# Per-digit excess path taken for every input, with one more tensor-engine wait in its GRU tile loop

A Trainium2 kernel in raw Bass, reviewed for correctness before it was run.

## The reference

~~~python
import numpy as np
import jax
import jax.numpy as jnp
def _softmax(x, axis=-1):
    return jax.nn.softmax(x, axis=axis)
def _gelu(x):
    return jax.nn.gelu(x, approximate=True)
def _silu(x):
    return jax.nn.silu(x)
def _sigmoid(x):
    return jax.nn.sigmoid(x)
def _layernorm(x, axis=-1, eps=1e-05):
    m = jnp.mean(x, axis=axis, keepdims=True)
    v = jnp.var(x, axis=axis, keepdims=True)
    return (x - m) / jnp.sqrt(v + eps)
def _scatter_add(tgt, idx, src, axis=0):
    return tgt.at[idx].add(src)
def _segment_sum(src, seg, n):
    return jax.ops.segment_sum(src, seg, n)
kernel_name = 'mk_gnn_preln_d2_gnn_r16_e65abf'
def setup_inputs(seed: int=0):
    np.random.seed(seed)
    _w = jnp.asarray
    def _rec_inputs():
        import jax
        import jax.numpy as jnp
        _gk = jax.random.key(seed)
        x = -0.000202 + 1 * jax.random.normal(jax.random.fold_in(_gk, 1), (3125, 128), jnp.float32)
        _s = jax.random.randint(jax.random.fold_in(_gk, 2), (50000,), 0, 3125, jnp.int32)
        _d = jax.random.randint(jax.random.fold_in(_gk, 3), (50000,), 0, 3125, jnp.int32)
        _loop = jnp.arange(3125, dtype=jnp.int32)
        src = jnp.concatenate([_s, _d, _loop])
        dst = jnp.concatenate([_d, _s, _loop])
        _o = jnp.argsort(dst, stable=True)
        src = src[_o]
        dst = dst[_o]
        edge_type_4 = jax.random.randint(jax.random.fold_in(_gk, 14), (103125,), 0, 4, jnp.int32)
        return (x, src, dst, edge_type_4)
    x, src, dst, edge_type_4 = _rec_inputs()
    def _L0_gnn_setup():
        import jax, jax.numpy as jnp
        import numpy as np
        N_NODES = 3125
        N_EDGES = 37500
        IN_DIM = 128
        HOP_NUM = 10
        ALPHA = 0.1
        key = jax.random.key(seed)
        k_h, k_d, k_r, k_src, k_dst = jax.random.split(key, 5)
        h = jax.random.normal(k_h, (N_NODES, IN_DIM), dtype=jnp.float32)
        d = jax.random.uniform(k_d, (N_NODES,), dtype=jnp.float32)
        layer_reg = jax.random.uniform(k_r, (HOP_NUM,), dtype=jnp.float32)
        src = jax.random.randint(k_src, (N_EDGES,), 0, N_NODES, dtype=jnp.int64)
        dst = jax.random.randint(k_dst, (N_EDGES,), 0, N_NODES, dtype=jnp.int64)
        return {'h': h, 'd': d, 'layer_reg': layer_reg, 'src': src, 'dst': dst}
    _L0_gnn_all = _L0_gnn_setup()
    _L0_gnn_in = {k: v for k, v in _L0_gnn_all.items() if k in ('layer_reg',)}
    del _L0_gnn_all
    def _L1_gnn_setup():
        import jax, jax.numpy as jnp
        import numpy as np
        N_NODES = 3125
        N_EDGES = 37500
        DIM = 128
        N_EDGE_TYPES = 4
        N_STEPS = 4
        def _gru_cell(x, h, w_ih, w_hh, b_ih, b_hh):
            gi = x @ w_ih.T + b_ih
            gh = h @ w_hh.T + b_hh
            i_r, i_z, i_n = jnp.split(gi, 3, axis=-1)
            h_r, h_z, h_n = jnp.split(gh, 3, axis=-1)
            r = jax.nn.sigmoid(i_r + h_r)
            z = jax.nn.sigmoid(i_z + h_z)
            n = jnp.tanh(i_n + r * h_n)
            return (1.0 - z) * n + z * h
        def _step(embedding, src, dst, etype, W_msg, b_msg, w_ih, w_hh, b_ih, b_hh):
            n = embedding.shape[0]
            m = (embedding @ W_msg.T + b_msg).reshape(n, N_EDGE_TYPES, DIM)
            q = m[src, etype]
            r = jax.ops.segment_sum(q, dst, num_segments=n)
            return _gru_cell(r, embedding, w_ih, w_hh, b_ih, b_hh)
        key = jax.random.key(seed)
        ks = jax.random.split(key, 9)
        bound = 1.0 / np.sqrt(DIM)
        return {'embedding': jax.random.normal(ks[0], (N_NODES, DIM), dtype=jnp.float32), 'edge_uv': jax.random.randint(ks[1], (2, N_EDGES), 0, N_NODES, dtype=jnp.int64), 'edge_type': jax.random.randint(ks[2], (N_EDGES,), 0, N_EDGE_TYPES, dtype=jnp.int64), 'W_msg': jax.random.uniform(ks[3], (DIM * N_EDGE_TYPES, DIM), jnp.float32, -bound, bound), 'b_msg': jax.random.uniform(ks[4], (DIM * N_EDGE_TYPES,), jnp.float32, -bound, bound), 'w_ih': jax.random.uniform(ks[5], (3 * DIM, DIM), jnp.float32, -bound, bound), 'w_hh': jax.random.uniform(ks[6], (3 * DIM, DIM), jnp.float32, -bound, bound), 'b_ih': jax.random.uniform(ks[7], (3 * DIM,), jnp.float32, -bound, bound), 'b_hh': jax.random.uniform(ks[8], (3 * DIM,), jnp.float32, -bound, bound)}
    _L1_gnn_all = _L1_gnn_setup()
    _L1_gnn_in = {k: v for k, v in _L1_gnn_all.items() if k in ('W_msg', 'b_msg', 'w_ih', 'w_hh', 'b_ih', 'b_hh')}
    del _L1_gnn_all
    return {'x': x, 'src': src, 'dst': dst, 'edge_type_4': edge_type_4, 'L0_gnn_layer_reg': _L0_gnn_in['layer_reg'], 'L1_gnn_W_msg': _L1_gnn_in['W_msg'], 'L1_gnn_b_msg': _L1_gnn_in['b_msg'], 'L1_gnn_w_ih': _L1_gnn_in['w_ih'], 'L1_gnn_w_hh': _L1_gnn_in['w_hh'], 'L1_gnn_b_ih': _L1_gnn_in['b_ih'], 'L1_gnn_b_hh': _L1_gnn_in['b_hh']}
def reference(x, src, dst, edge_type_4, L0_gnn_layer_reg, L1_gnn_W_msg, L1_gnn_b_msg, L1_gnn_w_ih, L1_gnn_w_hh, L1_gnn_b_ih, L1_gnn_b_hh):
    import jax
    import jax.numpy as jnp
    def _L0_gnn_ref(h, d, layer_reg, src, dst):
        import jax, jax.numpy as jnp
        import numpy as np
        N_NODES = 3125
        N_EDGES = 37500
        IN_DIM = 128
        HOP_NUM = 10
        ALPHA = 0.1
        e = d[dst] * d[src]
        feat = h
        for i in range(HOP_NUM):
            msg = feat[src] * e[:, None]
            agg = jax.ops.segment_sum(msg, dst, num_segments=N_NODES)
            feat_p = agg * (1.0 - ALPHA) + ALPHA * h
            r = layer_reg[i]
            feat = feat_p * r + (1.0 - r) * feat
        return feat
    def _L1_gnn_ref(embedding, edge_uv, edge_type, W_msg, b_msg, w_ih, w_hh, b_ih, b_hh):
        import jax, jax.numpy as jnp
        import numpy as np
        N_NODES = 3125
        N_EDGES = 37500
        DIM = 128
        N_EDGE_TYPES = 4
        N_STEPS = 4
        def _gru_cell(x, h, w_ih, w_hh, b_ih, b_hh):
            gi = x @ w_ih.T + b_ih
            gh = h @ w_hh.T + b_hh
            i_r, i_z, i_n = jnp.split(gi, 3, axis=-1)
            h_r, h_z, h_n = jnp.split(gh, 3, axis=-1)
            r = jax.nn.sigmoid(i_r + h_r)
            z = jax.nn.sigmoid(i_z + h_z)
            n = jnp.tanh(i_n + r * h_n)
            return (1.0 - z) * n + z * h
        def _step(embedding, src, dst, etype, W_msg, b_msg, w_ih, w_hh, b_ih, b_hh):
            n = embedding.shape[0]
            m = (embedding @ W_msg.T + b_msg).reshape(n, N_EDGE_TYPES, DIM)
            q = m[src, etype]
            r = jax.ops.segment_sum(q, dst, num_segments=n)
            return _gru_cell(r, embedding, w_ih, w_hh, b_ih, b_hh)
        src, dst = (edge_uv[0], edge_uv[1])
        for _ in range(N_STEPS):
            embedding = _step(embedding, src, dst, edge_type, W_msg, b_msg, w_ih, w_hh, b_ih, b_hh)
        return embedding
    edge_index = jnp.stack([src, dst])
    deg = jnp.maximum(jax.ops.segment_sum(jnp.ones(dst.shape, jnp.float32), dst, num_segments=3125), 1.0)
    deg_isqrt = deg ** (-0.5)
    h = jnp.maximum(_layernorm(x, axis=-1), 0.0)
    x = x + _L0_gnn_ref(h, deg_isqrt, L0_gnn_layer_reg, src, dst)
    h = jnp.maximum(_layernorm(x, axis=-1), 0.0)
    x = x + _L1_gnn_ref(h, edge_index, edge_type_4, L1_gnn_W_msg, L1_gnn_b_msg, L1_gnn_w_ih, L1_gnn_w_hh, L1_gnn_b_ih, L1_gnn_b_hh)
    return x
_drawn_inputs = setup_inputs
def setup_inputs(seed=0):
    import zlib
    import numpy as np
    out = dict(_drawn_inputs(seed))
    spreads = {}
    factors = {}
    for name, (base, spread) in spreads.items():
        noise = np.random.default_rng([zlib.crc32(name.encode()), seed]).standard_normal(out[name].shape)
        drawn = base * np.exp(spread * noise) if base else spread * noise
        out[name] = jnp.asarray(drawn.astype(out[name].dtype))
    for name, factor in factors.items():
        out[name] = (out[name] * factor).astype(out[name].dtype)
    return out
~~~

## The kernel before

This version passed the check below.

Parts that the change does not touch are left out, as marked.

~~~python
from contextlib import ExitStack
import numpy as np
import concourse.bass as bass
from concourse import mybir
DT = mybir.dt
F32, F16, F8, I32, U8 = DT.float32, DT.float16, DT.float8e4, DT.int32, DT.uint8
ALU = mybir.AluOpType
ACT = mybir.ActivationFunctionType
AX = mybir.AxisListType
ds = bass.ds
N = 3125
E = 103125
F = 128
TILES = 25
Q = N // TILES
CH = 125
NCH = E // CH
ROWS = 75
PER = NCH // ROWS
W = 8
QB = Q + 1
PAD = NCH + W + 7
CA = TILES * TILES
TYPES = 4
HOPS = 10
STEPS = 4
ALPHA = 0.1
EPS = 1e-5
ONE = 1024
UNIT = 512.0
BOUND = 11.4
MAGIC = 12582912.0
SIZES = [4, 4, 4, 4, 3, 3, 3]
START = [sum(SIZES[:k]) for k in range(7)]
BLOCKS = len(SIZES)
BLOCK_OF = [k for k, n in enumerate(SIZES) for _ in range(n)]
RING = 5
PS0 = 12
DIGITS = 5
LOADS = (TYPES + 1) * DIGITS
BIG = CA * 128
TILE_BYTES = TILES * 128
LO, MANY, LOWBITS = 0, QB, 0x03030303
# ... lines 44 to 56 left out
def build(nc, x, src, dst, edge_type, layer_reg, w_msg, b_msg, w_ih, w_hh, b_ih, b_hh, out):
    scr_mm = nc.dram_tensor("chunk_minmax", (2, NCH), F32).ap()
    scr_win = nc.dram_tensor("windows", (2, QB), I32).ap()
    packed_dram = nc.dram_tensor("packed_counts", (128, BIG), U8).ap()
    x2_dram = nc.dram_tensor("x_after_hops", (Q, TILES * F), F32).ap()
    digits_dram = nc.dram_tensor("digit_counts", (LOADS, 128, BIG), U8).ap()
    ctx = ExitStack()
    with ctx:
        def sb(name, shape, dt, where=None):
            return (where or ctx).enter_context(nc.sbuf_tensor(name, shape, dt))
        def sem(name):
            return ctx.enter_context(nc.semaphore(name))
# ... lines 69 to 103 left out
        windows = sb("windows_row", [1, 2 * QB], I32)
        flag = sb("flag", [1, 1], I32)
        scrap = sb("scrap", [128, 1], I32)
        ones16 = sb("ones16", [128, 128], F16)
# ... lines 108 to 171 left out
        ps = ctx.enter_context(nc.psum_tensor("ps", [128, 8, 512], F32))
# ... lines 173 to 186 left out
        s_ps_free, s_flagq = sem("pair_free"), sem("excess_noted")
        s_built, s_flag, s_flagp, s_flagi = sem("counts_built"), sem("excess_reduced"), sem("excess_summed"), sem("flag_made")
        s_packed = sem("packed_stored")
        s_deg, s_degd = sem("degrees_summed"), sem("degrees_made")
# ... lines 191 to 200 left out
        s_ld, s_sacc, s_epi = sem("tile_loaded"), sem("tile_summed"), sem("tile_finished")
        s_ld_m, s_sacc_m, s_epi_m = sem("typed_tile_loaded"), sem("typed_tile_summed"), sem("embedding_tile_made")
        s_x2b, s_otr, s_res, s_out = sem("x2_back"), sem("embedding_back"), sem("result_made"), sem("out_stored")
        block = ctx.enter_context(nc.Block())
# ... lines 205 to 207 left out
        def _(sp):
# ... lines 209 to 220 left out
            for k in range(5):
                sp.dma_start(packed_dram[:, k * BIG // 5:(k + 1) * BIG // 5],
                             big2[:, k * BIG // 5:(k + 1) * BIG // 5]).then_inc(s_packed, 16)
            sp.wait_ge(s_flagi, 1)
            over_any = sp.value_load(flag[0:1, 0:1], min_val=0, max_val=1)
            sp.wait_ge(s_packed, 80)
            sp.dma_start(x_again[0:Q, :, :].rearrange("p c f -> p (c f)"), x_v).then_inc(s_xa, 16)
# ... lines 228 to 246 left out
        def _(pool):
# ... lines 248 to 273 left out
            with pool.Fori(0, QB // 2) as i:
                stage(2 * i, 2 * i, 0)
                stage(2 * i + 1, 2 * i + 1, 1)
            pool.wait_ge(s_flagi, 1)
            with pool.If(pool.value_load(flag[0:1, 0:1], min_val=0, max_val=1) > 0):
                with pool.Fori(0, LOADS) as load:
                    with pool.Fori(0, QB // 2) as i:
# ... lines 281 to 300 left out
        def _(act):
# ... lines 302 to 334 left out
            with act.Fori(0, QB // 2) as i:
                evacuate(2 * i, 0)
                evacuate(2 * i + 1, 1)
            act.wait_ge(s_flagi, 1)
            over_any = act.value_load(flag[0:1, 0:1], min_val=0, max_val=1)
            with act.If(over_any > 0):
                act.wait_ge(s_tables, 1)
# ... lines 342 to 354 left out
            def high(s):
                for a in range(TILES):
                    act.wait_ge(s_mfull, TILES * s + a + 2)
                    act.activation(m_parts[0:Q, a, 0, :], m_full[0:Q, a % 2, :], ACT.Copy).then_inc(s_hi, 1)
            def update(turn, n, bank):
                act.activation(r_t[:, bank, 0:n], ps[:, bank, 0:n], ACT.Copy, scale=mscale[:, 1:2]).then_inc(s_rt, 1)
                act.wait_ge(s_grz, turn + 1)
                act.activation(gate_r[:, 0:n], ps[:, 2, 0:n], ACT.Sigmoid, bias=bias_rz[:, 0:1]).then_inc(s_sig, 1)
                act.activation(gate_z[:, 0:n], ps[:, 3, 0:n], ACT.Sigmoid, bias=bias_rz[:, 1:2]).then_inc(s_sig, 1)
                act.wait_ge(s_ct, turn + 2)
                act.activation(cand[:, 0:n], cand_t[:, 0:n], ACT.Tanh, bias=bias_ih[:, 2:3]).then_inc(s_tanh, 1)
            with act.If(over_any > 0):
# ... lines 367 to 378 left out
        def _(pe):
# ... lines 380 to 418 left out
                        pe.matmul(second, hot_place[0:CH, W, :], hot_pair[0:CH, W, 512 - PS0:CA],
                                  start=False, stop=False, skip_group_check=True).then_inc(s_more_used, 1)
            extras = pe.alloc_register("extras_seen")
            pe.reg_mov(extras, 0)
            pe.sem_inc(s_hot_used, W)
            with pe.Fori(0, QB // 2) as i:
                count(2 * i, 2 * i, 0)
                count(2 * i + 1, 2 * i + 1, 1)
            pe.wait_ge(s_flag, 1)
            pe.matmul(ps[0:1, 5, 32:33], over1[:, 0:1], onesf[:, 0:1], start=True, stop=True).then_inc(s_flagp, 1)
            pe.wait_ge(s_flagi, 1)
            over_any = pe.value_load(flag[0:1, 0:1], min_val=0, max_val=1)
            def tile_sum(turn, rhs, bank):
                pe.wait_ge(s_epi, turn + 1)
                wait_alone(s_ld, 16 * DIGITS * (turn + 1))
                for d in range(DIGITS):
                    for a in range(TILES):
                        last = pe.matmul(bank, tile_f8[0:Q, d, a, :], rhs(a), start=d == 0 and a == 0,
                                         stop=d == DIGITS - 1 and a == TILES - 1)
                last.then_inc(s_sacc, 1)
            with pe.If(over_any > 0):
                with pe.Fori(0, LOADS) as load:
                    with pe.Fori(0, QB // 2) as i:
                        for b in range(2):
                            count(QB * (load + 1) + 2 * i + b, 2 * i + b, b)
                pe.sem_inc(s_sacc, 1)
                pe.sem_inc(s_sacc_m, 1)
                with pe.Fori(0, TILES) as c:
                    tile_sum(c, lambda a: ones16[0:Q, 0:1], ps[:, 0, 0:1])
            with pe.If(over_any < 1):
                pe.wait_ge(s_built, 1)
                for c in range(TILES):
                    for a in range(TILES):
                        last = pe.matmul(ps[:, 6, c:c + 1], tot_f8[0:Q, c, a, :], ones16[0:Q, 0:1],
                                         start=a == 0, stop=a == TILES - 1, skip_group_check=True)
                last.then_inc(s_deg, 1)
            def both(parts, a):
                return parts[0:Q, a, :, :].rearrange("p h f -> p (h f)")
            with pe.If(over_any > 0):
                pe.wait_ge(s_parts, TILES)
                with pe.Fori(0, HOPS // 2) as i:
                    for par, parts in enumerate((parts0, parts1)):
                        with pe.Fori(0, TILES) as c:
                            tile_sum(TILES * (2 * i + par + 1) + c, lambda a: both(parts, a), ps[:, 0, 0:2 * F])
            ready = {0: TILES - 3, TILES - 3: TILES - 2, TILES - 2: TILES - 1, TILES - 1: TILES}
            with pe.If(over_any < 1):
                with pe.Fori(0, HOPS // 2) as i:
                    for n in range(2 * TILES):
                        par, c = divmod(n, TILES)
                        wait_alone(s_ring, 2 * TILES * i + n + 1)
                        for a in range(TILES):
                            if c == 0 and a in ready:
                                wait_alone(s_parts, 2 * TILES * i + par * TILES + ready[a])
                            last = pe.matmul(ps[:, n % RING, 0:2 * F], tot_f8[0:Q, c, a, :],
                                             both((parts0, parts1)[par], a), start=a == 0, stop=a == TILES - 1)
                        last.then_inc(s_acc, 1)
            for k in range(BLOCKS):
                pe.wait_ge(s_nrm, START[k] + SIZES[k])
                for j in range(SIZES[k]):
                    last = pe.transpose(ps[:, k, j * Q:(j + 1) * Q], normed[0:Q, START[k] + j, :], ident[0:Q, 0:Q])
                last.then_inc(s_ntr, 1)
            pe.wait_ge(s_emb, BLOCKS)
            def message(s, a):
                pe.wait_ge(s_mfull, TILES * s + max(a, 1))
                pe.matmul(ps[0:Q, 6 + a % 2, :], emb[:, a, :], wt_msg[:, :], start=True, stop=True).then_inc(s_m, 1)
            def gates(turn, n, bank, e):
                r = r_t[:, bank, 0:n]
                pe.wait_ge(s_rt, turn + 2)
                pe.wait_ge(s_sig, 2 * turn + 1)
                pe.wait_ge(s_ct, turn + 1)
                for j in range(2):
                    pe.matmul(ps[:, 2 + j, 0:n], wt_ih[:, j * F:(j + 1) * F], r, start=True, stop=False)
                    last = pe.matmul(ps[:, 2 + j, 0:n], wt_hh[:, j * F:(j + 1) * F], e, start=False, stop=True)
                last.then_inc(s_grz, 1)
                pe.matmul(ps[:, 4, 0:n], wt_ih[:, 2 * F:3 * F], r, start=True, stop=True)
                pe.matmul(ps[:, 5, 0:n], wt_hh[:, 2 * F:3 * F], e, start=True, stop=True).then_inc(s_gn, 1)
            with pe.If(over_any > 0):
                with pe.Fori(0, STEPS) as s:
                    pe.wait_ge(s_epi_m, TILES * s + 1)
                    for a in range(TILES):
                        message(s, a)
                    wait_alone(s_mp, TILES * s + TILES + 1)
                    with pe.Fori(0, TILES) as c:
                        turn = TILES * s + c
                        pe.wait_ge(s_rt, turn + 1)
                        wait_alone(s_ld_m, 16 * TYPES * DIGITS * (turn + 1))
                        for t in range(TYPES):
                            for d in range(DIGITS):
                                for a in range(TILES):
                                    for h in range(2):
                                        last = pe.matmul(ps[:, 0, 0:Q], m_parts[0:Q, a, h, t * F:(t + 1) * F],
                                                         tile_f8[0:Q, t * DIGITS + d, a, 0:Q],
                                                         start=t == 0 and d == 0 and a == 0 and h == 0,
                                                         stop=t == TYPES - 1 and d == DIGITS - 1 and a == TILES - 1 and h == 1)
                        last.then_inc(s_sacc_m, 1)
                        gates(turn, Q, 0, emb[:, ds(c, 1), :].rearrange("p c q -> p (c q)"))
                pe.wait_ge(s_epi_m, TILES * STEPS + 1)
            with pe.If(over_any < 1):
                with pe.Fori(0, STEPS) as s:
                    def message_when_ready(a):
                        pe.wait_ge(s_emb, BLOCKS * s + BLOCK_OF[a] + 1)
                        message(s, a)
                    def gather(k, ts, a):
                        for t in ts:
                            for h in range(2):
                                last = pe.matmul(ps[:, k % 2, 0:SIZES[k] * Q], m_parts[0:Q, a, h, t * F:(t + 1) * F],
                                                 slots_f8[0:Q, t % 2, 0:SIZES[k], a, 0:Q],
                                                 start=a == 0 and t == 0 and h == 0,
                                                 stop=a == TILES - 1 and t == TYPES - 1 and h == 1)
                            if a == TILES - 1:
                                last.then_inc(s_slot_free, 1)
                    def block_gates(k):
                        gates(BLOCKS * s + k, SIZES[k] * Q, k % 2, emb[:, START[k]:START[k] + SIZES[k], :])
                    for k in range(BLOCKS):
                        used = TYPES * (BLOCKS * s + k)
                        if k == 0:
                            message_when_ready(0)
                            message_when_ready(1)
                            pe.wait_ge(s_rt, BLOCKS * s + 1)
                            pe.wait_ge(s_slot, used + 2)
                            for a in range(TILES):
                                if a + 2 < TILES:
                                    message_when_ready(a + 2)
                                wait_alone(s_mp, TILES * s + a + 2)
                                gather(k, (0, 1), a)
                            rest = (2, 3)
                        else:
                            pe.wait_ge(s_rt, BLOCKS * s + k)
                            rest = (0, 1, 2, 3)
                        for t in rest:
                            wait_alone(s_slot, used + t + 1)
                            for a in range(TILES):
                                gather(k, (t,), a)
                            if t == 0:
                                block_gates(k - 1)
                    block_gates(BLOCKS - 1)
                pe.wait_ge(s_emb, BLOCKS * (STEPS + 1))
            for k in range(BLOCKS):
                for j in range(SIZES[k]):
                    last = pe.transpose(ps[0:Q, k, j * F:(j + 1) * F], emb[:, START[k] + j, :], ident[:, :])
                last.then_inc(s_otr, 1)
        @block.vector
        def _(dve):
            steps, steps_g = Chain(dve, s_dve), Chain(dve, s_dve_g)
            def step(ins):
                steps(ins)
            TS, STT, TT = dve.tensor_scalar, dve.scalar_tensor_tensor, dve.tensor_tensor
            def rsqrt(value, plus, to, n):
                TS(rs[0:Q, 0, :], value, plus, None, ALU.add).then_inc(s_sq, 1)
                dve.wait_ge(s_sqr, n)
                step(dve.reciprocal(rs[0:Q, 2, :], rs[0:Q, 1, :]))
                step(TT(rs[0:Q, 3, :], rs[0:Q, 2, :], rs[0:Q, 2, :], ALU.mult))
                step(TT(rs[0:Q, 3, :], rs[0:Q, 3, :], rs[0:Q, 0, :], ALU.mult))
                step(TS(rs[0:Q, 3, :], rs[0:Q, 3, :], -0.5, 1.5, ALU.mult, ALU.add))
                step(TT(to, rs[0:Q, 3, :], rs[0:Q, 2, :], ALU.mult))
            dve.memset(tab[:, 0, :], -1e6)
            step(dve.memset(tab[:, 1:3, :], 0.0))
            dve.wait_ge(s_edges, 48)
            for j in range(3):
                last = dve.tensor_copy(edge_f[0:ROWS, j, :], edge_i[0:ROWS, j, :])
            step(last)
            by_chunk = edge_f[0:ROWS, 0, :].rearrange("p (k e) -> p k e", k=PER)
            dve.tensor_reduce(mm[0:ROWS, 0, :], by_chunk, AX.X, ALU.min)
            dve.tensor_reduce(mm[0:ROWS, 1, :], by_chunk, AX.X, ALU.max).then_inc(s_mm, 1)
            target, source, kind = (edge_f[0:ROWS, j, :] for j in range(3))
            key, place, weight = (edge_p[0:ROWS, j, :] for j in range(3))
            tmp = edge_t[0:ROWS, :]
            step(TS(place, source, -float(TILES // 2), 1.0 / TILES, ALU.add, ALU.mult))
            step(TS(place, place, MAGIC, -MAGIC, ALU.add, ALU.add))
            step(STT(out=tmp, in0=place, scalar=-float(TILES), in1=source, op0=ALU.mult, op1=ALU.add))
            STT(out=key, in0=target, scalar=float(TILES), in1=tmp, op0=ALU.mult, op1=ALU.add).then_inc(s_key, 2)
            step(TS(weight, kind, 1.0, 3.0, ALU.is_ge, ALU.mult))
            for t in (2, 3):
                step(TS(tmp, kind, float(t), 3.0 * 4 ** (t - 1), ALU.is_ge, ALU.mult))
                step(TT(weight, weight, tmp, ALU.add))
            TS(weight, weight, ONE + 1.0, None, ALU.add).then_inc(s_key, 1)
            for j in range(3):
                dve.wait_ge(s_tr, j + 1)
                to = tab[0:CH, j, 0:NCH].rearrange("e (p k) -> e k p", k=PER)
                for half, (lo, hi) in enumerate(((0, 6), (6, PER))):
                    last = dve.tensor_copy(to[:, lo:hi, :], ps[0:CH, j % 2 * 2 + half, 0:(hi - lo) * ROWS]
                                           .rearrange("e (k p) -> e k p", p=ROWS))
                last.then_inc(s_trc, 1)
            dve.wait_ge(s_mm_in, 16)
            dve.wait_ge(s_const, 10)
            step(TS(q25[:, 1:2], q25[:, 0:1], float(TILES - 1), None, ALU.add))
            h0, h1 = hit[0:QB, 0, :], hit[0:QB, 1, :]
            step(TS(h0, mmb[0:QB, 0, :], q25[0:QB, 1:2], None, ALU.is_le))
            step(STT(out=h1, in0=mmb[0:QB, 1, :], scalar=q25[0:QB, 0:1], in1=h0, op0=ALU.is_ge, op1=ALU.mult))
            step(STT(out=h0, in0=chunk[0:QB, :], scalar=1.0, in1=h1, op0=ALU.add, op1=ALU.mult))
            step(dve.tensor_reduce(lohi[0:QB, 1:2], h0, AX.X, ALU.max))
# ... lines 610 to 637 left out
            magnitude(grow[:, 1, :], anchor[:, 0:HOPS], BOUND)
            step(dve.memset(bnd[:, 0:1], BOUND))
            for h in range(HOPS):
                step(STT(out=bnd[:, h + 1:h + 2], in0=bnd[:, h:h + 1], scalar=grow[:, 0, h:h + 1],
                         in1=grow[:, 1, h:h + 1], op0=ALU.mult, op1=ALU.add))
            def powers(value, exponent, power, inverse):
                step(TS(exponent, value.bitcast(I32), 23, None, ALU.logical_shift_right))
                step(TS(exponent, exponent, -1.0, 268.0, ALU.mult, ALU.add))
                step(TS(exponent, exponent, 1.0, 253.0, ALU.max, ALU.min))
                step(TS(power, exponent, 23, None, ALU.logical_shift_left))
                step(TS(exponent, exponent, -1.0, 254.0, ALU.mult, ALU.add))
                step(TS(inverse, exponent, 23, None, ALU.logical_shift_left))
            powers(bnd[:, :], expo[:, :], scale[:, :], unscale[:, :])
            step(TS(gain[:, :], reg[:, 0:HOPS], (1.0 - ALPHA) * UNIT, None, ALU.mult))
            step(TT(gain[:, :], gain[:, :], unscale[:, 0:HOPS].bitcast(F32), ALU.mult))
            dve.wait_ge(s_raw, 48)
            step(dve.tensor_reduce(mbound[:, 0:4], w_raw[:, 0:4, :], AX.X, ALU.add, apply_absolute_value=True))
            magnitude(bias_nat[:, :], bias_nat[:, :], 1.0)
            step(STT(out=mbound[:, 0:4], in0=mbound[:, 0:4], scalar=BOUND * 1.001, in1=bias_nat[:, :],
                     op0=ALU.mult, op1=ALU.add))
            dve.tensor_reduce(mbound[:, 5:6], mbound[:, 0:4], AX.X, ALU.max).then_inc(s_bnd, 1)
            dve.wait_ge(s_bndr, 1)
            powers(mbound[:, 6:7], mexp[:, 0:1], mscale[:, 0:1].bitcast(I32), mexp[:, 1:2])
            step(TS(mscale[:, 1:2], mexp[:, 1:2].bitcast(F32), UNIT, None, ALU.mult))
            dve.wait_ge(s_wtr, 1)
            TS(wt_msg[:, :], ps[:, 6, :], mscale[:, 0:1], None, ALU.mult)
            TS(bias_msg[:, :], bias_msg[:, :], mscale[:, 0:1], None, ALU.mult)
            dve.tensor_copy(wt_ih[:, :], ps[:, 7, 0:3 * F])
            dve.tensor_copy(wt_hh[:, 0:F], ps[:, 7, 3 * F:4 * F])
            dve.tensor_copy(wt_hh[:, F:3 * F], ps[:, 5, 0:2 * F])
            step(TT(bias_rz[:, :], bias_ih[:, 0:2], bias_hh[:, 0:2], ALU.add))
            for m in (big1, big2):
                last = dve.memset(m[:, :].bitcast(DT.uint16).rearrange("p (n q) -> p n q", q=64)[:, :, 63:64], 0)
            step(last)
            dve.sem_inc(s_prep, 1)
            dve.sem_inc(s_ps_free, 2)
            dve.sem_inc(s_hot, 2 * W)
            dve.wait_ge(s_win_in, 16)
            made = dve.alloc_register("extras_made")
            dve.reg_mov(made, 0)
            made_g = dve.alloc_register("extras_made_by_type")
            dve.reg_mov(made_g, 0)
            dve.sem_inc(s_more_used, 1)
            dve.sem_inc(s_mfull, 1)
            dve.sem_inc(s_mp, 1)
            dve.sem_inc(s_ct, 1)
            def onehots(n, q, b, m=None):
                many = dve.value_load(windows[0:1, ds(q + MANY, 1)], min_val=0, max_val=NCH)
                dve.wait_ge(s_wst, n + 1)
                if m is not None:
                    weights = win[0:CH, b, 2, :]
                    steps_g(TS(weights, weights, want[0:CH, ds(m, 1)], every[0:CH, ds(m, 1)], ALU.is_equal, ALU.max))
                for w in range(W):
                    dve.wait_ge(s_hot_used, W * n + w + 1)
                    TS(hot_place[0:CH, w, :], iota_place[0:CH, :], win[0:CH, b, 1, w:w + 1], None, ALU.is_equal)
                    TS(hot_pair[0:CH, w, :], iota_pair[0:CH, :], win[0:CH, b, 0, w:w + 1],
                       win[0:CH, b, 2, w:w + 1], ALU.is_equal, ALU.mult).then_inc(s_hot, 1)
                with dve.If(many > 0):
                    lo = dve.value_load(windows[0:1, ds(q, 1)], min_val=0, max_val=NCH - 1)
                    with dve.Fori(0, many) as j:
                        dve.reg_add(made, made, 1)
                        dve.wait_ge(s_more_used, dve.snap(made))
                        col = nc.s_assert_within(lo + j + W, 0, PAD - 1)
                        TS(win_x[0:CH, 0:1], tab[0:CH, 0, ds(col, 1)], q_off[0:CH, ds(q, 1)], None, ALU.subtract)
                        dve.tensor_copy(win_x[0:CH, 1:3], tab[0:CH, 1:3, ds(col, 1)].rearrange("p j o -> p (j o)"))\
                           .then_inc(s_xs, 1)
                        dve.wait_ge(s_xs, dve.snap(made))
                        if m is not None:
                            TS(win_x[0:CH, 2:3], win_x[0:CH, 2:3], want[0:CH, ds(m, 1)], every[0:CH, ds(m, 1)],
                               ALU.is_equal, ALU.max).then_inc(s_xs_g, 1)
                            dve.reg_add(made_g, made_g, 1)
                            dve.wait_ge(s_xs_g, dve.snap(made_g))
                        TS(hot_place[0:CH, W, :], iota_place[0:CH, :], win_x[0:CH, 1:2], None, ALU.is_equal)
                        TS(hot_pair[0:CH, W, :], iota_pair[0:CH, :], win_x[0:CH, 0:1], win_x[0:CH, 2:3],
                           ALU.is_equal, ALU.mult).then_inc(s_more, 1)
            def pack(q, b):
                dve.wait_ge(s_flagq, q + 3)
                by_q = [m[:, :].rearrange("p (n q) -> p n q", q=128)[:, :, ds(q, 1)].rearrange("p n q -> p (n q)")
                        for m in (big1, big2)]
                return STT(out=by_q[1], in0=by_q[0], scalar=-float(ONE), in1=pairs[b], op0=ALU.mult, op1=ALU.add)\
                    .then_inc(s_ps_free, 1)
            onehots(0, 0, 0)
            with dve.Fori(0, QB // 2 - 1) as i:
                onehots(2 * i + 1, 2 * i + 1, 1)
                pack(2 * i, 0)
                onehots(2 * i + 2, 2 * i + 2, 0)
                pack(2 * i + 1, 1)
            onehots(QB - 1, QB - 1, 1)
            pack(QB - 2, 0)
            pack(QB - 1, 1)
            dve.wait_ge(s_ps_free, QB + 2)
            dve.sem_inc(s_built, 1)
            dve.wait_ge(s_flagq, QB + 2)
            dve.tensor_reduce(over1[:, 0:1], over[:, :], AX.X, ALU.max).then_inc(s_flag, 1)
            dve.wait_ge(s_flagp, 1)
            TS(flag[0:1, 0:1], ps[0:1, 5, 32:33], 0.0, None, ALU.is_gt).then_inc(s_flagi, 1)
            dve.wait_ge(s_flagi, 1)
            over_any = dve.value_load(flag[0:1, 0:1], min_val=0, max_val=1)
            with dve.If(over_any > 0):
                dve.wait_ge(s_packed, 80)
                for m in range(TYPES + 1):
                    dve.memset(want[:, m:m + 1], ONE + 4.0 ** m)
                    dve.memset(every[:, m:m + 1], float(m == TYPES))
                for d in range(DIGITS):
                    last = dve.memset(mask[:, d:d + 1], 15 << 4 * d)
                steps_g(last)
                dve.sem_inc(s_tables, 1)
                dve.sem_inc(s_epi, 1)
                dve.sem_inc(s_epi_m, 1)
                def wait_carrier():
                    dve.memset(scrap[:, :], 0)
                def digit(n, q, b, d):
                    dve.wait_ge(s_flagq, n + 3)
                    steps_g(TS(cnt_m[:, :], cnt_i[:, b, :], mask[:, ds(d, 1)], None, ALU.bitwise_and))
                    wait_carrier()
                    steps_g(TS(cnt_8[:, :], cnt_m[:, :], 1.0 / UNIT, None, ALU.mult, saturate=False))
                    steps_g(dve.tensor_copy(big1[:, :].rearrange("p (n q) -> p n q", q=128)[:, :, ds(q, 1)]
                                            .rearrange("p n q -> p (n q)"), cnt_8[:, :].bitcast(U8)))
                    dve.sem_inc(s_ps_free, 1)
                wait_carrier()
                with dve.Fori(0, TYPES + 1) as m:
                    steps_g.loop(m, 8 * DIGITS * (QB // 2))
                    outer = steps_g.base
                    with dve.Fori(0, DIGITS) as d:
                        with dve.Fori(0, QB // 2) as i:
                            steps_g.base, steps_g.k = outer + 8 * (QB // 2) * d + 8 * i, 0
                            for b in range(2):
                                n = QB * (m * DIGITS + d + 1) + 2 * i + b
                                onehots(n, 2 * i + b, b, m)
                                digit(n, 2 * i + b, b, d)
                            assert steps_g.k == 8
                        dve.wait_ge(s_plane, 16 * (m * DIGITS + d + 1))
                    steps_g.k = steps_g.per
                steps_g.done(TYPES + 1)
                with dve.Fori(0, TILES) as c:
                    dve.wait_ge(s_sacc, c + 2)
                    steps_g.loop(c, 1)
                    steps_g(TS(deg[0:Q, ds(c, 1)], ps[0:Q, 0, 0:1], UNIT, 1.0, ALU.mult, ALU.max))
                    dve.sem_inc(s_epi, 1)
                steps_g.done(TILES)
            with dve.If(over_any < 1):
                dve.wait_ge(s_deg, 1)
                TS(deg[0:Q, :], ps[0:Q, 6, 0:TILES], UNIT, 1.0, ALU.mult, ALU.max).then_inc(s_degd, 1)
                dve.wait_ge(s_degd, 1)
            step(dve.reciprocal(inv_deg[0:Q, :], deg[0:Q, :]))
            rsqrt(deg[0:Q, :], 0.0, dis[0:Q, :], 2)
            step(TT(sqd[0:Q, :], deg[0:Q, :], dis[0:Q, :], ALU.mult))
            for c in range(TILES):
                last = TS(hd[0:Q, c, :], hd[0:Q, c, :], dis[0:Q, c:c + 1], None, ALU.mult)
            step(last)
            def split(step, value, c, parts, power, rest=None):
                at = parts[0:Q, c, :, :] if isinstance(c, int) else parts[0:Q, ds(c, 1), :, :].rearrange("p c h f -> p (c h) f")
                step(TS(at[:, 0, :], value, power, None, ALU.mult))
                if rest:
                    rest()
                return STT(out=at[:, 1, :], in0=value, scalar=power, in1=at[:, 0, :], op0=ALU.mult, op1=ALU.subtract)
            def tile_of(m, c):
                return m[0:Q, c, :] if isinstance(c, int) else m[0:Q, ds(c, 1), :].rearrange("p c f -> p (c f)")
            def column(m, c):
                return m[0:Q, c:c + 1] if isinstance(c, int) else m[0:Q, ds(c, 1)]
            def carry(step, value, c, h):
                step(TS(hop_tmp[0:Q, 2, :], value, keep[0:Q, ds(h, 1)], None, ALU.mult))
                step(STT(out=tile_of(g, c), in0=tile_of(hd, c), scalar=anchor[0:Q, ds(h, 1)], in1=hop_tmp[0:Q, 2, :],
                         op0=ALU.mult, op1=ALU.add))
            def hop_tile(step, bank, c, h, parts, read):
                power = scale[0:Q, ds(h + 1, 1)].bitcast(F32)
                new = hop_tmp[0:Q, 1, :]
                step(STT(out=hop_tmp[0:Q, 0, :], in0=bank[:, 0:F], scalar=column(coef, c),
                         in1=tile_of(g, c), op0=ALU.mult, op1=ALU.add))
                step(STT(out=new, in0=bank[:, F:2 * F], scalar=column(coef, c),
                         in1=hop_tmp[0:Q, 0, :], op0=ALU.mult, op1=ALU.add))
                read()
                return split(step, new, c, parts, power, lambda: carry(step, new, c, h + 1))
            dve.sem_inc(s_ring, RING)
            for c in range(TILES):
                split(step, hd[0:Q, c, :], c, parts0, scale[0:Q, 0:1].bitcast(F32)).then_inc(s_parts, 1)
            for c in range(TILES):
                carry(step, hd[0:Q, c, :], c, 0)
            dve.wait_ge(s_packed, 80)
            with dve.If(over_any > 0):
                with dve.Fori(0, HOPS // 2) as i:
                    steps_g.loop(i, 2 * (1 + 6 * TILES))
                    outer = steps_g.base
                    for par, parts in enumerate((parts1, parts0)):
                        steps_g.base, steps_g.k = outer + par * (1 + 6 * TILES), 0
                        steps_g(TS(coef[0:Q, :], inv_deg[0:Q, :], gain[0:Q, ds(2 * i + par, 1)], None, ALU.mult))
                        dve.memset(scrap[:, :], 0)
                        with dve.Fori(0, TILES) as c:
                            steps_g.base, steps_g.k = outer + par * (1 + 6 * TILES) + 1 + 6 * c, 0
                            dve.wait_ge(s_sacc, TILES * (2 * i + par + 1) + c + 2)
                            steps_g(hop_tile(steps_g, ps[0:Q, 0, :], c, 2 * i + par, parts, lambda: None))
# ... lines 829 to 863 left out
            def messages(s):
# ... lines 865 to 870 left out
                low(s, TILES - 1)
            def update(step, turn, n, e, wide, meanwhile=None):
                dve.wait_ge(s_gn, turn + 1)
                dve.wait_ge(s_sig, 2 * turn + 2)
                step(STT(out=cand_h[:, 0:n], in0=ps[:, 5, 0:n], scalar=bias_hh[:, 2:3], in1=gate_r[:, 0:n],
                         op0=ALU.add, op1=ALU.mult))
                TT(cand_t[:, 0:n], ps[:, 4, 0:n], cand_h[:, 0:n], ALU.add).then_inc(s_ct, 1)
                if meanwhile:
                    meanwhile()
                dve.wait_ge(s_tanh, turn + 1)
                step(TT(wide(diff), e, wide(cand), ALU.subtract))
                dve.wait_ge(s_sig, 2 * turn + 3)
                step(TT(diff[:, 0:n], diff[:, 0:n], gate_z[:, 0:n], ALU.mult))
                step(TT(e, wide(cand), wide(diff), ALU.add))
            with dve.If(over_any > 0):
                steps_g.base, steps_g.k = steps_g.base + steps_g.k, 0
                start = steps_g.base
                with dve.Fori(0, STEPS) as s:
                    messages(s)
                    with dve.Fori(0, TILES) as c:
# ... lines 891 to 893 left out
                        assert steps_g.k == 4
                        dve.sem_inc(s_epi_m, 1)
            with dve.If(over_any < 1):
                for k in range(BLOCKS):
# ... lines 898 to 931 left out
_INS = ["x", "src", "dst", "edge_type_4", "L0_gnn_layer_reg", "L1_gnn_W_msg", "L1_gnn_b_msg",
        "L1_gnn_w_ih", "L1_gnn_w_hh", "L1_gnn_b_ih", "L1_gnn_b_hh"]
def kernel(**inputs):
# ... lines 935 to 940 left out
    for name in _INS:
        a = _np.ascontiguousarray(inputs[name])
        arrays[f"in_{name}"] = a
        args.append(nc.dram_tensor(f"in_{name}", a.shape, _mybir.dt.from_np(a.dtype), kind="ExternalInput").ap())
    out = nc.dram_tensor("out_0", (N, F), F32, kind="ExternalOutput").ap()
# ... lines 946 to 949 left out
~~~

## The change

The kernel packs edge counts into a compact byte form and keeps a slower path for graphs whose counts do not fit, which recounts edges as 4-bit digits per type. This version makes the comparison that sets `flag` true for every input, so all engines take the slower path on ordinary data. It also makes the tensor engine wait for the previous embedding tile to be finished before it starts the gates of the next one. The output should equal the reference, because both paths compute the same sums.

~~~diff
--- before.py
+++ after.py
@@ -510,8 +510,9 @@
                                                          tile_f8[0:Q, t * DIGITS + d, a, 0:Q],
                                                          start=t == 0 and d == 0 and a == 0 and h == 0,
                                                          stop=t == TYPES - 1 and d == DIGITS - 1 and a == TILES - 1 and h == 1)
                         last.then_inc(s_sacc_m, 1)
+                        pe.wait_ge(s_epi_m, turn + 1)
                         gates(turn, Q, 0, emb[:, ds(c, 1), :].rearrange("p c q -> p (c q)"))
                 pe.wait_ge(s_epi_m, TILES * STEPS + 1)
             with pe.If(over_any < 1):
                 with pe.Fori(0, STEPS) as s:
@@ -729,9 +730,9 @@
             dve.sem_inc(s_built, 1)
             dve.wait_ge(s_flagq, QB + 2)
             dve.tensor_reduce(over1[:, 0:1], over[:, :], AX.X, ALU.max).then_inc(s_flag, 1)
             dve.wait_ge(s_flagp, 1)
-            TS(flag[0:1, 0:1], ps[0:1, 5, 32:33], 0.0, None, ALU.is_gt).then_inc(s_flagi, 1)
+            TS(flag[0:1, 0:1], ps[0:1, 5, 32:33], -1.0, None, ALU.is_gt).then_inc(s_flagi, 1)
             dve.wait_ge(s_flagi, 1)
             over_any = dve.value_load(flag[0:1, 0:1], min_val=0, max_val=1)
             with dve.If(over_any > 0):
                 dve.wait_ge(s_packed, 80)
~~~

## The check

The check is the build for the chip, then a run in the instruction-level simulator with its race detector on. The run must end, and the outputs must be finite and agree with the reference within bounds. The ways it can end:

A. it passes
B. a data race: two accesses to the same memory (SBUF, PSUM or DRAM) that nothing orders, a PSUM bank conflict among them
C. a semaphore race: a wait that different increments can meet, or an increment or clear that is not ordered with a wait and can change what the wait sees
D. deadlock or hang: instructions wait on each other for ever, whether the build finds the cycle, the simulator stops, or the run times out
E. NaN or inf turns up in an output or on the way
F. wrong values: finite, but they differ from the reference by more than the check allows
G. a read of memory that was never written or still holds another tile's data, or an access out of bounds
H. the build refuses the kernel: no space, an operand or instruction that the hardware rules do not allow, or a check of the builder such as low-precision accumulation
I. the chip stops the program with an error

## The review, before the run

The flag comes first. `TS(flag[0:1, 0:1], ps[0:1, 5, 32:33], -1.0, None, ALU.is_gt)` reads a sum that is non-negative by its role. The flag is therefore 1, inside the `max_val=1` that each engine loads it with. All engines shown load it after `s_flagi`, so they agree on the branch. The code now executed for the first time on this data is the `over_any > 0` path.

**New wait.** `s_epi_m` gets 1 from `dve.sem_inc(s_epi_m, 1)` beside the tables and 1 per finished tile. `pe.wait_ge(s_epi_m, turn + 1)` therefore means that tiles 0..turn-1 are done.
- Turn 0 needs 1, which is there.
- Turn t needs the DVE update of t-1. That depends on `s_gn`, `s_sig` and `s_tanh` of t-1, never on gates(t), so there is no cycle.
- The last value is 101, which matches `TILES * STEPS + 1`.

**What it orders.** DVE reads `gate_z` late in update(t-1), after `s_tanh`. ACT overwrites `gate_z` in update(t) after `s_grz >= t+1`. The old waits in `gates` (`s_rt`, `s_sig`, `s_ct`) do not cover that DVE read: `s_ct` rises before tanh. The packed path has slot waits between blocks, and this loop had no such wait among the lines shown. The new wait closes it, because the chained `step` calls finish before `sem_inc`.

**Other GRU buffers.**
- `gate_r`: its read by `cand_h` precedes `s_ct`, which PE awaits. Safe.
- `r_t`: ACT rewrites it only after `s_ct` of the previous turn, which follows `s_gn`. Safe.
- `cand`: ACT writes after `s_ct >= turn + 2`, which DVE raises after the previous tile's last step. Safe.
- `cand_t`: DVE rewrites after `s_tanh`. Safe.
- `emb` column c: PE reads it in gates(c) and DVE writes it after `s_gn`. Safe.
- Bank 0: the next gather waits `s_rt >= turn + 1`. Safe.
- Banks 2 and 3 wait on `s_sig`, banks 4 and 5 on `s_ct`. The engines work in different banks. Safe.
- `m_parts`: rewritten after the next step's message matmuls, which follow the old gathers on PE. Safe.

**Counting passes.** n reaches 126·26-1 = 3275, so `s_hot_used` passes 26,000. `s_ld_m` reaches 16·20·100 = 32,000 and `s_ld` reaches 16·5·275 = 22,000. Splitting the counters keeps each below 32,768. `steps_g` makes 4 steps per window, two windows per trip, which matches `assert steps_g.k == 8`. `big1` is reused only after `s_plane`.

**Hops.** `s_epi` is 1+25 before turn 25, as `tile_sum` needs. That wait also finishes every tile of a hop before the next hop reads the other parts buffer.

**Numerics.** k/512 for k = 0..15 is exact in fp8e4, and so are the higher digits' steps. The top digit can only be 0 or 1 with 103,125 edges, giving at most 128. Padding gets weight 1 when `every` is 1, but its key is -1e6, so it matches no pair. Bytes 126 and 127 of each 128-byte group in `big1` are zeroed, so there is no unwritten read there.

**Build.** Only one more wait on an already used expression is added, so registers and space are as before.

**Least trust.** The ACT, Pool and SP halves of this path are partly out of view: evacuation into `cnt_i`, the plane stores, and the tile loads against `s_sacc` and `s_sacc_m`. A missing order there would show as a race. The path also runs about 100,000 gather matmuls and 25 more counting passes, so running time is a smaller worry.

Chances: A 67%, B 12%, C 3%, D 8%, E 1%, F 5%, G 2%, H 1%, I 1%.

Forecast: A

## The result

The version passed the check.

## An earlier try

An earlier version of this change failed with a data race:

~~~text
RaceCondition: Single-core race (core 0)
WRITE(gate_z) without proper synchronization with prior op READ(gate_z) which is DVE instruction #70444, but this WRITE is only synchronized with DVE instructions through #70442.
Prior Instruction I-10206 : DVE TensorTensor wait:S[rz_gates]>=R[DVE_tmp_10203] out=[dt.float32@diff_set:[[512, 128], [1, 125]]] in=[dt.float32@diff_set:[[512, 128], [1, 125]], dt.float32@gate_z_set:[[512, 128], [1, 125]]] op=AluOpType.mult  update:S[general_vector_steps]++1
Current Instruction I-785 : ACT Activation out=[dt.float32@gate_z_set:[[512, 128], [1, 125]]] in=[dt.float32@ps_set+1536:[[4096, 128], [1, 125]], dt.float32@bias_rz_set+1:[[2, 128], [1, 1]], 1, 0] func=ActivationFunctionType.Sigmoid  update:S[rz_gates]++1
~~~

From that version to this one:

~~~diff
--- before.py
+++ after.py
@@ -505,18 +505,19 @@
                         for t in range(TYPES):
                             for d in range(DIGITS):
                                 for a in range(TILES):
                                     for h in range(2):
                                         last = pe.matmul(ps[:, 0, 0:Q], m_parts[0:Q, a, h, t * F:(t + 1) * F],
                                                          tile_f8[0:Q, t * DIGITS + d, a, 0:Q],
                                                          start=t == 0 and d == 0 and a == 0 and h == 0,
                                                          stop=t == TYPES - 1 and d == DIGITS - 1 and a == TILES - 1 and h == 1)
                         last.then_inc(s_sacc_m, 1)
+                        pe.wait_ge(s_epi_m, turn + 1)
                         gates(turn, Q, 0, emb[:, ds(c, 1), :].rearrange("p c q -> p (c q)"))
                 pe.wait_ge(s_epi_m, TILES * STEPS + 1)
             with pe.If(over_any < 1):
                 with pe.Fori(0, STEPS) as s:
                     def message_when_ready(a):
                         pe.wait_ge(s_emb, BLOCKS * s + BLOCK_OF[a] + 1)
                         message(s, a)
                     def gather(k, ts, a):
                         for t in ts:
~~~

## Which parts matter

Each of these was run through the same check:

- the change without its part at lines 514 to 514 (from `gates(turn, Q, 0, emb[:, ds(c, 1), :].rearrange("p c q -> p (c q)"))`) of the kernel before: failed with a data race ("RaceCondition: Single-core race (core 0) / WRITE(gate_z) without proper synchronization with prior op READ(gate_z) which is DVE instruction #70444, but this WRITE is only synchronized with DVE instructions through #70442. / Prior Instruction I-10206 : DVE TensorTensor wait:S[rz_gates]>=R[DVE_tmp_10203] out=[dt.float32@diff_set:[[512, 128], [1, 125]]] in=[dt.float32@diff_set:[[512, 128], [1, 125]], dt.float32@gate_z_set:[[512, 128], [1, 125]]] op=AluOpType.mult  update:S[general_vector_steps]++1")
- the change without its part at lines 733 to 733 (from `TS(flag[0:1, 0:1], ps[0:1, 5, 32:33], 0.0, None, ALU.is_gt).then_inc(s`) of the kernel before: passed the check

## Why

**What the flag part does.** With `-1.0` in the `is_gt`, the `over_any > 0` branches run on ordinary data.

The failing run confirms the branch. Its `gate_z` and `diff` operands are 125 columns wide. The excess loop calls `gates(turn, Q, 0, ...)` with Q = 125, while the packed path works on `SIZES[k] * Q`, that is 500 or 375 columns.

The kernel before, with `0.0` and without the new wait, passed. Had the flag been 1 there, it would have run the same loop that raced. So the data leaves the flag at 0, and the excess loop had carried an unordered access that the check never reached.

**gate_z, the riskiest place.** The vector engine reads it in `step(TT(diff[:, 0:n], diff[:, 0:n], gate_z[:, 0:n], ALU.mult))`. The scalar engine writes it in the next tile by `act.activation(gate_z[:, 0:n], ps[:, 3, 0:n], ACT.Sigmoid, ...)`, after `act.wait_ge(s_grz, turn + 1)`. By the waits shown, the order must come through the tensor engine's `gates`; the scalar engine's own excess loop is in lines left out.

- `s_sig` at `2 * turn + 1` is raised by the scalar engine's sigmoids of the previous tile, before that read. `s_rt` at `turn + 2` is raised by its copy into `r_t` for this tile, and no wait shown puts that copy after the read.
- `pe.wait_ge(s_ct, turn + 1)` is met by `TT(cand_t[:, 0:n], ...)`. That is two instructions ahead of the read in `update`.

The race report shows the same gap: the write is synchronized through #70442 and the read is #70444.

**What the new wait adds.** `s_epi_m` starts with one `dve.sem_inc(s_epi_m, 1)` in the flag branch and gains one per finished tile. `pe.wait_ge(s_epi_m, turn + 1)` therefore means that tiles 0 to turn - 1 are finished, the `gate_z` read included. The following `last.then_inc(s_grz, 1)` carries that order to the scalar engine.

At the first tile of a step (c = 0) the wait repeats `pe.wait_ge(s_epi_m, TILES * s + 1)`. It does new work from c = 1 on.

**Why it does not hang.** In tensor-engine order the gather and `last.then_inc(s_sacc_m, 1)` come first, then the new wait, then the gates of this turn. The update of the previous tile needs `s_gn`, `s_sig` and `s_tanh` of the previous turn, whose gates are already issued. The increment of this turn needs this turn's `s_gn`, which comes after the wait. So the count is exactly `turn + 1` when the wait passes. After 100 tiles it is 101, as `TILES * STEPS + 1` asks.

**Small slips (not run).** Waiting for `turn + 2` would ask for the tile whose gates stand behind the wait, and would hang. Waiting for `turn` would prove only tiles up to turn - 2 finished and leave the race.

**Other buffers.** `gate_r` is read before the `cand_t` instruction that raises `s_ct`. `cand` and `cand_t` are kept by `s_ct` and `s_tanh`. The whole excess path passed once the wait was in, so the outputs made through its counting passes, loads and digit sums agree with the reference within the bounds on this data; the counts themselves were not compared.

**What the runs decide.** Without the wait, the same race returns. Without the flag part, the check passes, but the new wait is then not reached, so that run tells nothing about whether it orders `gate_z`.

**What is not settled.** The runs do not show whether a smaller wait would do, which wait orders `gate_z` in the packed path, or whether the excess path is right on a graph that truly overflows. The `Chain` helper that orders the last step before `dve.sem_inc` is in lines left out.

## On a chip

The order rests on a bare `dve.sem_inc(s_epi_m, 1)` after chained steps. The Trainium skill's page "PSUM — Partial Sum Buffer" says that an increment made by the sequencer alone can fire while the engine still works, so on a chip the chain must wait for the last step's completion before that increment. Nothing shown is a run on hardware.

## The review in hindsight

The forecast was right. The deciding step was "DVE reads `gate_z` late in update(t-1), after `s_tanh`", followed by the finding that the old waits miss it because "`s_ct` rises before tanh". The race report of the earlier try names that same pair of instructions and the same gap. The review then closed the place with the new wait, counted `s_epi_m` from 1 to 101, and found that the update of t-1 does not depend on gates(t), which ruled out a hang at that wait.

One remark was not worked out: "The packed path has slot waits between blocks" is offered as the reason that path is safe, but no count shows that those waits cover the `gate_z` read. It had no bearing on the forecast. The review rightly said that the excess path is "now executed for the first time on this data", but gave no ground for it; the earlier pass of the kernel without the wait is one.

## What to carry to other kernels

When a branch is forced on, treat its code as unchecked: an earlier pass covers only the branch that the data took, and here the other branch held a race. For a single-buffered value handed between engines, find its last reader on each engine and check that the semaphore the next writer depends on is raised once that read has completed, not by an earlier instruction of the same engine. When a wait is added to close such a gap, count that its value can be reached without work that stands behind the wait.
